# A change to a kernel

A Trainium2 kernel in raw Bass. Each change is traced through the code before it is run; then its result is given, and at the end why.

## The inputs

From the reference program:

~~~python
kernel_name = 'mk_xattn_seq_d2_seqx_r2_f9e0b3'
~~~

The reference program's inputs, by name, type and shape:

~~~text
x: float32 [64, 256, 512]
ctx_512: float32 [64, 256, 256]
L0_xattn_Wq: float32 [512, 512]
L0_xattn_bq: float32 [512]
L0_xattn_Wk: float32 [256, 512]
L0_xattn_bk: float32 [512]
L0_xattn_Wv: float32 [256, 512]
L0_xattn_bv: float32 [512]
L0_xattn_Wo: float32 [512, 512]
L0_xattn_bo: float32 [512]
L1_xattn_Wq: float32 [512, 512]
L1_xattn_bq: float32 [512]
L1_xattn_Wk: float32 [256, 512]
L1_xattn_bk: float32 [512]
L1_xattn_Wv: float32 [256, 512]
L1_xattn_bv: float32 [512]
L1_xattn_gamma: float32 [512]
L1_xattn_beta: float32 [512]
~~~

## The kernel

This version passes the check below. Parts that the changes do not touch are left out, as marked.

~~~python
import concourse.bass as bass
from concourse import mybir
from contextlib import ExitStack
P = 128
NSEQ, S, D, L = 64, 256, 512, 256
H = 512
PAIRS = NSEQ // 2
DT, LT, HT, ST = D // P, L // P, H // P, S // P
# ... lines 9 to 17 stand in the diff
SC_FRONT = ["S0a", "S0b"]
class Ring:
    def __init__(self, front, body):
        self.front, self.body = front, body
        self.last = [n for n in body if n not in front or n in ("G2", "G3")]
# ... lines 23 to 26 left out
    def number(self, name, i, last=False):
        if i is None:
            return self.index(name, i, last)
        return i * len(self.body) + (len(self.front) + self.index(name, i, last))
    def bank(self, name, i, last=False):
        return self.index(name, i, last) % 2
TP, PJ, SC, OT = (Ring(TP_FRONT, TP_BODY), Ring(PJ_FRONT, PJ_BODY), Ring(SC_FRONT, SC_BODY),
                  Ring([], OT_BODY))
def build(nc, x, ctxt, Wq0, bq0, Wk0, Wv0, bv0, Wo0, bo0, Wq1, Wk1, bk1, Wv1, bv1, gamma, beta, out):
# ... lines 36 to 38 left out
    c_v = ctxt.rearrange("(n s) (p q) d -> n p s (q d)", s=2, q=ST)
    o_v = out.rearrange("(n s) (p q) d -> n p s (q d)", s=2, q=ST)
    with ExitStack() as stack:
        def sb(name, shape, dt=f32):
            return stack.enter_context(nc.sbuf_tensor(name, shape, dt))
        def split(name, shape):
            return [sb(name + "_hi", shape, f32r), sb(name + "_lo", shape, f32r)]
        def sem(name):
            return stack.enter_context(nc.semaphore(name))
        ident = sb("ident", [P, P])
        A0 = split("A0", [P, DT, L])
# ... lines 50 to 57 stand in the diff
        bv1_b = sb("bv1_b", [P, D])
        gamma_b = sb("gamma_b", [P, D])
        beta_b = sb("beta_b", [P, D])
        bcol = sb("bcol", [P, 3, HT])
        half = sb("half", [P, 2 * ST])
        X = sb("X", [P, 2 * ST, D])
        R = [sb(f"R{n}", [P, 2 * ST, D]) for n in range(2)]
        Y = sb("Y", [P, 2 * ST, D])
        C = sb("C", [P, 2 * ST, L])
# ... lines 67 to 71 left out
        E0 = sb("E0", [P, 2 * ST, S])
        PT = split("PT", [P, 2, ST, S])
        PcT = split("PcT", [P, 2, LT, S])
        yT = split("yT", [P, 2, DT, S])
# ... lines 76 to 85 stand in the diff
        ve, rstd, nmu, nmr = (sb(n, [P, 4]) for n in ("ve", "rstd", "nmu", "nmr"))
        bank = [stack.enter_context(nc.psum_tensor(f"bank{n}", [P, 512], f32)) for n in range(8)]
        tp_bank, pj_bank, sc_bank, ot_bank = bank[0:2], bank[2:4], bank[4:6], bank[6:8]
        w_in = [sem(f"w_in{n}") for n in range(7)]
        b_in = sem("b_in")
        const_set = sem("const_set")
        su_full = sem("su_full")
        su_act, su_dve = sem("su_act"), sem("su_dve")
        x_in, c_in, y_out = sem("x_in"), sem("c_in"), sem("y_out")
        tp_full, tp_hi, tp_free = sem("tp_full"), sem("tp_hi"), sem("tp_free")
        pj_full, pj_hi, pj_free = sem("pj_full"), sem("pj_hi"), sem("pj_free")
        sc_full, sc_free = sem("sc_full"), sem("sc_free")
        ot_full, ot_free = sem("ot_full"), sem("ot_free")
        neg_max = sem("neg_max")
        rz1_set = sem("rz1_set")
# ... lines 101 to 108 stand in the diff
        Y_mul = sem("Y_mul")
# ... lines 110 to 122 stand in the diff
        block = stack.enter_context(nc.Block())
        def fp(ap):
            return ap.bitcast(f32)
        @block.sync
        def _(sp):
            def rows(a):
                return a.rearrange("(t p) n -> p t n", p=P)
            sp.dma_start(WqN, rows(Wq0)).then_inc(w_in[0], 16)
# ... lines 131 to 142 stand in the diff
                first = isinstance(n, int) and n == 1
                sp.wait_ge(tp_full, TP.number("cT1", None if first else n - 2) + 1)
                sp.wait_ge(Cs_set, n)
                sp.dma_start(C[:, :, :].rearrange("p (s q) l -> p s (q l)", s=2), c_v[n]).then_inc(c_in, 16)
                sp.wait_ge(R_set, n)
                sp.dma_start(X[:, :, :].rearrange("p (s q) d -> p s (q d)", s=2), x_v[n]).then_inc(x_in, 16)
            def store(i):
# ... lines 150 to 167 stand in the diff
                for n, s in enumerate(src):
                    last = nc.tensor.transpose(dst[:, n * P:(n + 1) * P], s, ident[:, :])
                return last
            pe.wait_ge(const_set, 2)
            pe.wait_ge(w_in[0], 16)
            for h in range(HT):
                transposes(bank[h], [WqN[:, d, h::HT] for d in range(DT)]).then_inc(su_full, 1)
            pe.wait_ge(w_in[1], 16)
            for h in range(0, HT, 2):
                transposes(bank[4 + h // 2], [WkN[:, l, k::HT] for k in (h, h + 1)
                                              for l in range(LT)]).then_inc(su_full, 1)
            pe.wait_ge(w_in[2], 16)
            for h in range(0, HT, 2):
                transposes(bank[6 + h // 2], [WvN[:, l, k::HT] for k in (h, h + 1)
                                              for l in range(LT)]).then_inc(su_full, 1)
            pe.wait_ge(su_act, 4)
            pe.wait_ge(su_dve, 3)
# ... lines 185 to 191 left out
            pe.wait_ge(b_in, 7 * 16)
# ... lines 193 to 208 left out
            pe.wait_ge(su_dve, 10)
            pe.wait_ge(w_in[4], 16)
            for h in range(HT):
                transposes(bank[h], [WqN[:, d, h::HT] for d in range(DT)]).then_inc(su_full, 1)
            pe.wait_ge(w_in[5], 16)
            for h in range(0, HT, 2):
                transposes(bank[4 + h // 2], [WkN[:, l, k::HT] for k in (h, h + 1)
                                              for l in range(LT)]).then_inc(su_full, 1)
            pe.wait_ge(su_act, 11)
            pe.wait_ge(su_dve, 12)
# ... lines 219 to 221 left out
                                            start=(h == 0), stop=(h == HT - 1))
            last.then_inc(su_full, 1)
            for d in range(DT):
                for h in range(HT):
# ... lines 226 to 232 stand in the diff
                    pe.wait_ge(free, k - 1)
            def tp(name, i, last, src):
                take(TP, name, i, last, tp_free)
                transposes(tp_bank[TP.bank(name, i, last)], src).then_inc(tp_full, 1)
            def tp_ready(name, i, last):
                pe.wait_ge(tp_free, TP.number(name, i, last) + 1)
            def pj_ready(name, i, last):
                pe.wait_ge(pj_free, PJ.number(name, i, last) + 1)
            def cT_(l, i):
                tp(f"cT{l}", i, False, [C[:, r, l * P:(l + 1) * P] for r in range(4)])
            def xT_(d, i):
                tp(f"xT{d}", i, False, [X[:, r, d * P:(d + 1) * P] for r in range(4)])
            def u_(l, i):
                take(PJ, f"u{l}", i, False, pj_free)
                product(pj_bank[PJ.bank(f"u{l}", i)][:, :], lambda a, t: A0[a][:, t, l * P:(l + 1) * P],
                        lambda b, t: xT[b][:, t, :], DT).then_inc(pj_full, 1)
            def G_(d, i, last):
                take(PJ, f"G{d}", i, last, pj_free)
                product(pj_bank[PJ.bank(f"G{d}", i, last)][:, :],
                        lambda a, t: A1T[a][:, t, d * P:(d + 1) * P],
                        lambda b, t: cT[b][:, t, :], LT).then_inc(pj_full, 1)
# ... lines 254 to 269 left out
            def Pc_(s, i, last, par):
                name = "P" + "ab"[s]
                tp_ready("PT" + "ab"[s], i, last)
                if s == 0:
                    pe.wait_ge(Cs_set, i + 1)
                take(PJ, name, i, last, pj_free)
                for l in range(LT):
                    done = product(pj_bank[PJ.bank(name, i, last)][:, l * S:(l + 1) * S],
                                   lambda a, t: Cs[par][a][:, 2 * s + t, l * P:(l + 1) * P],
                                   lambda b, t: PT[b][:, s, t, :], ST)
                done.then_inc(pj_full, 1)
            def out_(r, i, last):
                s, q = divmod(r, ST)
                if q == 0:
                    pj_ready("P" + "ab"[s], i, last)
                take(OT, f"out{r}", i, last, ot_free)
                product(ot_bank[OT.bank(f"out{r}", i)][:, :], lambda a, t: PcT[a][:, s, t, q * P:(q + 1) * P],
                        lambda b, t: Bv[b][:, t, :], LT).then_inc(ot_full, 1)
            def yT_(s, n, i, last):
                pe.wait_ge(ot_free, OT.number(f"out{2 * s + 1}", i, last) + 1)
                tp(f"yT{'ab'[s]}{n}", i, last, [R_(i, last)[:, 2 * s + q, d * P:(d + 1) * P]
                                                for d in (2 * n, 2 * n + 1) for q in range(ST)])
            def S1_(s, i, last):
# ... lines 293 to 297 left out
                for m in range(ST):
                    c = s * S + m * P
                    done = product(sc_bank[SC.bank(name, i, last)][:, m * S:(m + 1) * S],
                                   lambda a, t: G[a][:, t, c:c + P],
                                   lambda b, t: yT[b][:, s, t, :], DT)
                done.then_inc(sc_full, 1)
            def wc_(s, i, last, par):
                name = "w" + "ab"[s]
                pe.wait_ge(w_lo, 2 * i + (s + 1))
                take(PJ, name, i, last, pj_free)
                for l in range(LT):
                    done = product(pj_bank[PJ.bank(name, i, last)][:, l * S:(l + 1) * S],
                                   lambda a, t: Cs[par][a][:, 2 * s + t, l * P:(l + 1) * P],
                                   lambda b, t: w[b][:, s, t, :], ST)
# ... lines 312 to 332 stand in the diff
            pe.wait_ge(c_in, 16)
            cT_(0, None)
            cT_(1, None)
# ... lines 336 to 346 left out
            def body(i, par, last):
                R_now[0] = R[par]
                PT_(0, i, last)
# ... lines 350 to 398 stand in the diff
            body(1, 1, False)
            with pe.Fori(1, PAIRS // 2 - 1) as j:
                body(2 * j, 0, False)
                body(2 * j + 1, 1, False)
# ... lines 403 to 405 left out
        def _(act):
            def copy(dst, src, **kw):
                return nc.scalar.activation(dst, src, ACT.Copy, **kw)
            for n, v in enumerate((bq0, bv0, bk1)):
                act.dma_start(bcol[:, n, :], v.rearrange("(p t) -> p t", p=P)).then_inc(b_in, 16)
            for dst, v in ((c1_b, bo0), (bv1_b, bv1), (gamma_b, gamma), (beta_b, beta)):
                act.dma_start(dst[:, :], v.rearrange("(a n) -> a n", a=1).to_broadcast([P, D])
                              ).then_inc(b_in, 16)
            for h in range(HT):
                act.wait_ge(su_full, h + 1)
                copy(WqT[:, h, :], bank[h][:, :]).then_inc(su_act, 1)
            act.wait_ge(su_full, 10)
            for n in range(2):
                copy(A0[0][:, 2 * n:2 * n + 2, :], bank[n][:, :].rearrange("p (a b) -> p a b", a=2),
                     scale=SCALE).then_inc(su_act, 1)
            act.wait_ge(su_full, 12)
            copy(Bv[0][:, 0, :], bank[4][:, :])
            copy(Bv[0][:, 1, :], bank[5][:, :]).then_inc(su_act, 1)
            for h in range(HT):
                act.wait_ge(su_full, 14 + h)
                copy(WqT[:, h, :], bank[h][:, :]).then_inc(su_act, 1)
            act.wait_ge(w_in[6], 16)
            copy(V1[0][:, :, :], WvN).then_inc(su_act, 1)
# ... lines 429 to 438 stand in the diff
                src = pj_bank[PJ.bank(name, i, last)][:, :]
                if bias is None:
# ... lines 441 to 450 stand in the diff
                                                sc_bank[SC.bank(name, i, last)][:, q * S:(q + 1) * S],
                                                ACT.Exp, bias=nmax[:, r:r + 1], accum_out=Z[:, r:r + 1])
                done.then_inc(sc_free, 1)
            def w_(s, i):
                act.wait_ge(rz1_set, 2 * i + (s + 1))
                for m in range(ST):
                    r = 2 * s + m
# ... lines 458 to 473 stand in the diff
                    if not (isinstance(i, int) and i == 0):
                        act.wait_ge(y_out, 16 * i)
                nc.scalar.activation(Y[:, r, :], R[par][:, r, :], ACT.Identity, bias=nmr[:, r:r + 1],
                                     scale=rstd[:, r:r + 1]).then_inc(Y_set, 1)
            def context(i, par):
                act.wait_ge(c_in, 16 * i + 16)
                if not (isinstance(i, int) and i < 2):
                    act.wait_ge(pj_full, PJ.number("wb", i - 2) + 1)
                copy(Cs[par][0][:, :, :], C[:, :, :]).then_inc(Cs_hi, 1)
            def cT_(l, i):
                tp(f"cT{l}", i, False, cT[0][:, l, :])
            def xT_(d, i):
                tp(f"xT{d}", i, False, xT[0][:, d, :])
            def u_(l, i):
                pj(f"u{l}", i, False, uT[0][:, l, :], c0[:, l:l + 1])
            def G_(d, i, last):
# ... lines 490 to 497 stand in the diff
                xT_(d, None)
            u_(0, None)
# ... lines 500 to 549 stand in the diff
                body(2 * j, 0, False)
                body(2 * j + 1, 1, False)
            body(PAIRS - 2, 0, False)
            body(PAIRS - 1, 1, True)
            for r in range(4):
                normalise(r, PAIRS - 1, 1)
        @block.vector
        def _(dve):
# ... lines 558 to 563 stand in the diff
                nc.vector.tensor_copy(WkT[:, h:h + 2, :], bank[4 + h // 2][:, :].rearrange(
# ... lines 565 to 571 stand in the diff
                dve.wait_ge(su_full, 7 + h // 2)
                nc.vector.tensor_copy(WvT[:, h:h + 2, :], bank[6 + h // 2][:, :].rearrange(
                    "p (a b) -> p a b", a=2)).then_inc(su_dve, 1)
            for n in range(2):
                dve.wait_ge(su_act, 5 + n)
                nc.vector.scalar_tensor_tensor(
                    A0[1][:, 2 * n:2 * n + 2, :].rearrange("p a b -> p (a b)"), bank[n][:, :], SCALE,
                    fp(A0[0][:, 2 * n:2 * n + 2, :].rearrange("p a b -> p (a b)")),
                    ALU.mult, ALU.subtract).then_inc(su_dve, 1)
            dve.wait_ge(su_full, 11)
            nc.vector.tensor_scalar(c0[:, :], bank[2][:, 0:LT], SCALE, None, ALU.mult).then_inc(su_dve, 1)
            dve.wait_ge(su_act, 7)
            minus(Bv[1][:, 0, :], bank[4][:, :], Bv[0][:, 0, :])
            minus(Bv[1][:, 1, :], bank[5][:, :], Bv[0][:, 1, :]).then_inc(su_dve, 1)
            dve.wait_ge(su_full, 13)
            nc.vector.tensor_tensor(c1_b[:, :], bank[3][:, :], c1_b[:, :], ALU.add).then_inc(su_dve, 1)
            for h in range(0, HT, 2):
                dve.wait_ge(su_full, 18 + h // 2)
                nc.vector.tensor_copy(WkT[:, h:h + 2, :], bank[4 + h // 2][:, :].rearrange(
                    "p (a b) -> p a b", a=2)).then_inc(su_dve, 1)
            dve.wait_ge(su_act, 12)
            minus(V1[1][:, :, :], WvN, V1[0][:, :, :]).then_inc(su_dve, 1)
            for l in range(LT):
                dve.wait_ge(su_act, 13 + l)
                nc.vector.scalar_tensor_tensor(A1T[1][:, l, :], bank[6 + l][:, :], SCALE,
                                               fp(A1T[0][:, l, :]), ALU.mult, ALU.subtract
# ... lines 598 to 605 stand in the diff
            def pj(name, i, last, dst, hi, bias=None):
                dve.wait_ge(pj_hi, PJ.number(name, i, last) + 1)
                src = pj_bank[PJ.bank(name, i, last)][:, :]
                if bias is None:
                    minus(dst, src, hi).then_inc(pj_free, 1)
                else:
                    nc.vector.scalar_tensor_tensor(dst, src, bias, fp(hi), ALU.add, ALU.subtract
                                                   ).then_inc(pj_free, 1)
            def maxima(layer, s, i, last):
                name = f"S{layer}" + "ab"[s]
                dve.wait_ge(sc_full, SC.number(name, i, last) + 1)
                nmax = nmax0 if layer == 0 else nmax1
                nc.vector.tensor_reduce(nmax[:, 2 * s:2 * s + 2],
                                        sc_bank[SC.bank(name, i, last)][:, :].rearrange("p (a b) -> p a b", a=ST),
                                        AX.X, ALU.max, negate=True).then_inc(neg_max, 1)
            def cT_(l, i):
                tp(f"cT{l}", i, False, cT[1][:, l, :], cT[0][:, l, :])
            def xT_(d, i):
                tp(f"xT{d}", i, False, xT[1][:, d, :], xT[0][:, d, :])
            def u_(l, i):
                pj(f"u{l}", i, False, uT[1][:, l, :], uT[0][:, l, :], c0[:, l:l + 1])
            def G_(d, i, last):
# ... lines 628 to 633 stand in the diff
            def x1(r, i, last, par):
# ... lines 635 to 643 stand in the diff
                                               ).then_inc(ot_free, 1)
            def w_inv(s, i, last):
                dve.wait_ge(sc_free, SC.number("S1" + "ab"[s], i, last) + 1)
                nc.vector.reciprocal(rz1[:, 2 * s:2 * s + 2], Z1[:, 2 * s:2 * s + 2]).then_inc(rz1_set, 1)
            def w_(s, i):
                dve.wait_ge(w_hi, 2 * i + (s + 1))
                for m in range(ST):
                    r = 2 * s + m
                    done = nc.vector.scalar_tensor_tensor(w[1][:, s, m, :], E1[:, r, :], rz1[:, r:r + 1],
                                                          fp(w[0][:, s, m, :]), ALU.mult, ALU.subtract)
# ... lines 654 to 674 stand in the diff
                nc.vector.tensor_scalar(nmu[:, :], msum[:, :, 0], -0.5, None, ALU.mult).then_inc(mv_set, 1)
            for l in range(LT):
                cT_(l, None)
            for d in range(DT):
                xT_(d, None)
            u_(0, None)
            u_(1, None)
            G_(0, None, False)
# ... lines 683 to 736 stand in the diff
            pool.wait_ge(const_set, 1)
            nc.gpsimd.affine_select(out=ident[:, :], in_=ident[:, :], compare_op=ALU.not_equal, fill=1.0,
                                    base=0, pattern=[[-1, P]], channel_multiplier=1).then_inc(const_set, 1)
            def context(i, par):
                pool.wait_ge(Cs_hi, i + 1)
                nc.gpsimd.tensor_tensor(Cs[par][1][:, :, :], C[:, :, :], fp(Cs[par][0][:, :, :]),
                                        ALU.subtract).then_inc(Cs_set, 1)
            def residual(i, par, first=False):
                pool.wait_ge(tp_full, TP.number("xT3", None if first else i - 1) + 1)
                if not (isinstance(i, int) and i < 2):
                    pool.wait_ge(Y_set, 4 * i - 4)
# ... lines 748 to 758 stand in the diff
                pool.wait_ge(norm_step, i + 1)
                nc.gpsimd.tensor_tensor(nmr[:, :], nmu[:, :], rstd[:, :], ALU.mult).then_inc(norm_set, 1)
            def finish(i):
                for r in range(5):
                    if r < 4:
                        pool.wait_ge(Y_set, 4 * i + (r + 1))
                        nc.gpsimd.tensor_tensor(Y[:, r, :], Y[:, r, :], gamma_b[:, :], ALU.mult
                                                ).then_inc(Y_mul, 1)
                    if r > 0:
                        pool.wait_ge(Y_mul, 4 * i + r)
                        done = nc.gpsimd.tensor_tensor(Y[:, r - 1, :], Y[:, r - 1, :], beta_b[:, :], ALU.add)
                done.then_inc(Y_done, 1)
            def body(i, par, first=False):
# ... lines 772 to 782 stand in the diff
            with pool.Fori(1, PAIRS // 2 - 1) as j:
# ... lines 784 to 794 stand in the diff
def kernel(**inputs):
    import numpy as _np
    import concourse.bacc as _bacc
# ... lines 798 to 809 left out
~~~

## The check

Each version is built for the chip and then run in the instruction-level simulator with its race detector on. The run must end, and the outputs must be finite and agree with the reference within bounds. A version can fail by a data race, a semaphore race, a deadlock, NaN or inf, wrong values, a read of memory that it has not written, or a refusal by the build. The simulator fills memory that was never written with NaN and refuses most reads of bytes that still belong to an earlier tile.

## Change 1, to the kernel above

~~~diff
--- before.py
+++ after.py
@@ -9,9 +9,10 @@
 W = 2 * S
 SCALE = float(H) ** -0.5
 EPS = 1e-6
-TP_BODY = ["PTa", "PTb", "cT0", "cT1", "xT0", "xT1", "xT2", "xT3", "yTa0", "yTa1", "yTb0", "yTb1"]
+TP_BODY = ["PTa", "PTb", "cT0", "cT1", "xT0", "xT1", "xT2", "xT3", "yTa0", "yTa1", "yTb0", "yTb1",
+           "sa", "sb"]
 PJ_BODY = ["G2", "G3", "Pa", "Pb", "u0", "u1", "wa", "G0", "wb", "G1"]
-SC_BODY = ["S1a", "S1b", "S0a", "S0b", "sa", "sb"]
+SC_BODY = ["S1a", "S0a", "S1b", "S0b"]
 OT_BODY = ["out0", "out1", "out2", "out3", "pred0", "pred1", "pred2", "pred3"]
 TP_FRONT = ["cT0", "cT1", "xT0", "xT1", "xT2", "xT3"]
 PJ_FRONT = ["u0", "u1", "G0", "G1"]
@@ -50,8 +51,10 @@
         Bv = split("Bv", [P, LT, D])
         A1T = split("A1T", [P, LT, D])
         V1 = split("V1", [P, LT, D])
-        ones = sb("ones", [P, 2], f32r)
+        pick = sb("pick", [P, P], f32r)
+        pick_f = sb("pick_f", [P, P])
         ones_f = sb("ones_f", [P, P])
+        bvK = sb("bvK", [P, D], f32r)
         c0 = sb("c0", [P, LT])
         g1 = sb("g1", [P, DT])
         c1_b = sb("c1_b", [P, D])
@@ -76,10 +79,9 @@
         E1 = sb("E1", [P, 2 * ST, S])
         w = split("w", [P, 2, ST, S])
         wcT = split("wcT", [P, 2, LT, S])
-        sbv = sb("sbv", [P, 2, D])
+        srow = sb("srow", [P, 2, S], f32r)
         nmax0, Z0, rz0 = sb("nmax0", [P, 4]), sb("Z0", [P, 4]), sb("rz0", [P, 4])
         nmax1, Z1, rz1 = sb("nmax1", [P, 4]), sb("Z1", [P, 4]), sb("rz1", [P, 4])
-        s_sb = sb("s_sb", [P, 4])
         stats = sb("stats", [P, 4, 6])
         msum = sb("msum", [P, 4, 2])
         mdif, msq, vin = (sb(n, [P, 4]) for n in ("mdif", "msq", "vin"))
@@ -101,8 +103,6 @@
         w_hi, w_lo = sem("w_hi"), sem("w_lo")
         Cs_set = sem("Cs_set")
         R_set = sem("R_set")
-        sbv_set = sem("sbv_set")
-        R_sbv = sem("R_sbv")
         mv_set = sem("mv_set")
         norm_set = sem("norm_set")
         Y_set = sem("Y_set")
@@ -110,13 +110,14 @@
         Y_done = sem("Y_done")
         Cs_hi = sem("Cs_hi")
         norm_step = sem("norm_step")
-        dve_step = sem("dve_step")
+        rz0_set = sem("rz0_set")
+        ln_step = sem("ln_step")
         XS = X[:, :, :].rearrange("p a b -> p (a b)")
         WqN = R[0][:, :, :]
         WqT = R[1][:, :, :]
         WkN = E0[:, :, :].rearrange("p a b -> p (a b)").rearrange("p (t n) -> p t n", t=LT)
         WkT = E1[:, :, :]
-        WvN = sbv[:, :, :]
+        WvN = C[:, :, :].rearrange("p a b -> p (a b)").rearrange("p (t n) -> p t n", t=LT)
         WvT = XS[:, 0:HT * L].rearrange("p (t n) -> p t n", t=HT)
         WoN = Y[:, :, :]
         bvw = XS[:, HT * L:HT * L + HT * P].rearrange("p (t n) -> p t n", t=HT)
@@ -131,12 +132,13 @@
             sp.dma_start(WkN, rows(Wk0)).then_inc(w_in[1], 16)
             sp.dma_start(WvN, rows(Wv0)).then_inc(w_in[2], 16)
             sp.dma_start(WoN, Wo0.rearrange("(p t) n -> p t n", p=P)).then_inc(w_in[3], 16)
-            sp.dma_start(C[:, :, :].rearrange("p (s q) l -> p s (q l)", s=2), c_v[0]).then_inc(c_in, 16)
             sp.wait_ge(su_full, 6)
             sp.dma_start(WqN, rows(Wq1)).then_inc(w_in[4], 16)
             sp.dma_start(WkN, rows(Wk1)).then_inc(w_in[5], 16)
             sp.wait_ge(su_full, 8)
             sp.dma_start(WvN, rows(Wv1)).then_inc(w_in[6], 16)
+            sp.wait_ge(su_dve, 13)
+            sp.dma_start(C[:, :, :].rearrange("p (s q) l -> p s (q l)", s=2), c_v[0]).then_inc(c_in, 16)
             sp.wait_ge(su_full, 13)
             sp.dma_start(X[:, :, :].rearrange("p (s q) d -> p s (q d)", s=2), x_v[0]).then_inc(x_in, 16)
             def load(n):
@@ -150,18 +152,19 @@
                 sp.wait_ge(Y_done, i + 1)
                 sp.dma_start(o_v[i], Y[:, :, :].rearrange("p (s q) d -> p s (q d)", s=2)).then_inc(y_out, 16)
             load(1)
-            with sp.Fori(2, PAIRS) as n:
+            load(2)
+            with sp.Fori(3, PAIRS) as n:
                 load(n)
-                store(n - 2)
-            store(PAIRS - 2)
-            store(PAIRS - 1)
+                store(n - 3)
+            for n in range(PAIRS - 3, PAIRS):
+                store(n)
             sp.wait_ge(y_out, 16 * PAIRS)
         @block.tensor
         def _(pe):
-            def product(dst, stat, mov, k):
+            def product(dst, stat, mov, k, first=True):
                 for t in range(k):
                     for n, (a, b) in enumerate(((0, 0), (0, 1), (1, 0))):
-                        last = nc.tensor.matmul(dst, stat(a, t), mov(b, t), start=(t == 0 and n == 0),
+                        last = nc.tensor.matmul(dst, stat(a, t), mov(b, t), start=(first and t == 0 and n == 0),
                                                 stop=(t == k - 1 and n == 2))
                 return last
             def transposes(dst, src):
@@ -226,7 +229,7 @@
                     last = nc.tensor.matmul(bank[5][:, d:d + 1], WqT[:, h, d * P:(d + 1) * P],
                                             bcol[:, 2, h:h + 1], start=(h == 0), stop=(h == HT - 1))
             last.then_inc(su_full, 1)
-            pe.wait_ge(su_dve, 16)
+            pe.wait_ge(su_dve, 17)
             def take(ring, name, i, last, free):
                 k = ring.number(name, i, last)
                 if not (isinstance(k, int) and k < 2):
@@ -312,21 +315,23 @@
                 done.then_inc(pj_full, 1)
             def s_(s, i, last):
                 name = "s" + "ab"[s]
-                take(SC, name, i, last, sc_free)
-                for q in range(ST):
-                    for t in range(ST):
-                        for a in range(2):
-                            done = nc.tensor.matmul(sc_bank[SC.bank(name, i, last)][:, 2 * q:2 * q + 2],
-                                                    w[a][:, s, t, q * P:(q + 1) * P], ones[:, :],
-                                                    start=(t == 0 and a == 0), stop=(t == ST - 1 and a == 1))
-                done.then_inc(sc_full, 1)
+                take(TP, name, i, last, tp_free)
+                dst = tp_bank[TP.bank(name, i, last)][:, 0:S]
+                for t in range(ST):
+                    for b in range(2):
+                        done = nc.tensor.matmul(dst, pick[:, :], w[b][:, s, t, :], start=(t == 0 and b == 0),
+                                                stop=(t == ST - 1 and b == 1))
+                done.then_inc(tp_full, 1)
             def pred_(r, i, last):
                 s, q = divmod(r, ST)
                 if q == 0:
                     pj_ready("w" + "ab"[s], i, last)
+                    tp_ready("s" + "ab"[s], i, last)
                 take(OT, f"pred{r}", i, last, ot_free)
-                product(ot_bank[OT.bank(f"pred{r}", i)][:, :], lambda a, t: wcT[a][:, s, t, q * P:(q + 1) * P],
-                        lambda b, t: V1[b][:, t, :], LT).then_inc(ot_full, 1)
+                dst = ot_bank[OT.bank(f"pred{r}", i)][:, :]
+                nc.tensor.matmul(dst, srow[:, s, q * P:(q + 1) * P], bvK[:, :], start=True, stop=False)
+                product(dst, lambda a, t: wcT[a][:, s, t, q * P:(q + 1) * P],
+                        lambda b, t: V1[b][:, t, :], LT, first=False).then_inc(ot_full, 1)
             R_now = [None]
             def R_(i, last):
                 return R_now[0]
@@ -350,49 +355,42 @@
                 G_(2, i, last)
                 PT_(1, i, last)
                 G_(3, i, last)
-                Pc_(0, i, last, par)
                 if not last:
                     pe.wait_ge(c_in, 16 * i + 32)
                     cT_(0, i)
+                Pc_(0, i, last, par)
+                if not last:
+                    cT_(1, i)
                 Pc_(1, i, last, par)
                 if not last:
-                    cT_(1, i)
-                out_(0, i, last)
-                if not last:
                     pe.wait_ge(x_in, 16 * i + 32)
-                    xT_(0, i)
-                out_(1, i, last)
-                if not last:
-                    xT_(1, i)
-                out_(2, i, last)
-                if not last:
-                    xT_(2, i)
-                out_(3, i, last)
-                if not last:
-                    xT_(3, i)
+                for r in range(4):
+                    if not last:
+                        xT_(r, i)
+                    out_(r, i, last)
                 yT_(0, 0, i, last)
                 if not last:
                     tp_ready("xT3", i, last)
                     u_(0, i)
                 yT_(0, 1, i, last)
+                if not last:
+                    u_(1, i)
                 yT_(1, 0, i, last)
-                if not last:
-                    u_(1, i)
+                S1_(0, i, last)
                 yT_(1, 1, i, last)
-                S1_(0, i, last)
-                S1_(1, i, last)
                 if not last:
                     pj_ready("u1", i, last)
                     S0_(0, i)
+                S1_(1, i, last)
+                wc_(0, i, last, par)
+                if not last:
                     S0_(1, i)
-                wc_(0, i, last, par)
-                if not last:
                     G_(0, i, last)
                 s_(0, i, last)
                 wc_(1, i, last, par)
+                s_(1, i, last)
                 if not last:
                     G_(1, i, last)
-                s_(1, i, last)
                 for r in range(4):
                     pred_(r, i, last)
             body(0, 0, False)
@@ -429,10 +427,10 @@
             act.wait_ge(su_full, 20)
             for l in range(LT):
                 copy(A1T[0][:, l, :], bank[6 + l][:, :], scale=SCALE).then_inc(su_act, 1)
-            def tp(name, i, last, dst):
+            def tp(name, i, last, dst, cols=slice(0, 512)):
                 k = TP.number(name, i, last)
                 act.wait_ge(tp_full, k + 1)
-                copy(dst, tp_bank[TP.bank(name, i, last)][:, :]).then_inc(tp_hi, 1)
+                copy(dst, tp_bank[TP.bank(name, i, last)][:, cols]).then_inc(tp_hi, 1)
             def pj(name, i, last, dst, bias=None):
                 k = PJ.number(name, i, last)
                 act.wait_ge(pj_full, k + 1)
@@ -441,10 +439,10 @@
                     copy(dst, src).then_inc(pj_hi, 1)
                 else:
                     nc.scalar.activation(dst, src, ACT.Identity, bias=bias).then_inc(pj_hi, 1)
-            def exps(layer, s, i, last, count):
+            def exps(layer, s, i, last):
                 name = f"S{layer}" + "ab"[s]
                 E, Z, nmax = (E0, Z0, nmax0) if layer == 0 else (E1, Z1, nmax1)
-                act.wait_ge(neg_max, count)
+                act.wait_ge(neg_max, SC.number(name, i, last) + 1)
                 for q in range(ST):
                     r = 2 * s + q
                     done = nc.scalar.activation(E[:, r, :],
@@ -458,16 +456,7 @@
                     done = copy(w[0][:, s, m, :], E1[:, r, :], scale=rz1[:, r:r + 1])
                 done.then_inc(w_hi, 1)
             def s_(s, i, last):
-                name = "s" + "ab"[s]
-                act.wait_ge(sc_full, SC.number(name, i, last) + 1)
-                copy(s_sb[:, 2 * s:2 * s + 2], sc_bank[SC.bank(name, i, last)][:, 0:2 * ST:2]
-                     ).then_inc(sc_free, 1)
-                act.wait_ge(sc_free, SC.number(name, i, last) + 1)
-                for q in range(ST):
-                    r = 2 * s + q
-                    if not (isinstance(i, int) and i == 0 and r < 2):
-                        act.wait_ge(R_sbv, 4 * i + (r - 1))
-                    copy(sbv[:, q, :], bv1_b[:, :], scale=s_sb[:, r:r + 1]).then_inc(sbv_set, 1)
+                tp("s" + "ab"[s], i, last, srow[:, s, :], slice(0, S))
             def normalise(r, i, par):
                 if r == 0:
                     act.wait_ge(norm_set, i + 1)
@@ -490,8 +479,15 @@
                 pj(f"G{d}", i, last, G[0][:, d, :], g1[:, d:d + 1])
             def flat(t, s):
                 return t[:, s, :, :].rearrange("p a b -> p (a b)")
+            def yT_(s, n, i, last):
+                tp(f"yT{'ab'[s]}{n}", i, last, yT[0][:, s, 2 * n:2 * n + 2, :].rearrange("p a b -> p (a b)"))
+            act.wait_ge(b_in, 7 * 16)
+            for r in (0, 32):
+                copy(bvK[r:r + 1, :], bv1_b[r:r + 1, :])
+            copy(w[0][64:65, :, :, :].rearrange("p a b c -> p (a b c)")[:, 0:D], bv1_b[64:65, :]
+                 ).then_inc(su_act, 1)
             context(0, 0)
-            act.wait_ge(su_dve, 16)
+            act.wait_ge(su_dve, 17)
             for l in range(LT):
                 cT_(l, None)
             for d in range(DT):
@@ -500,50 +496,52 @@
             u_(1, None)
             G_(0, None, False)
             G_(1, None, False)
-            exps(0, 0, None, False, 1)
-            exps(0, 1, None, False, 2)
+            exps(0, 0, None, False)
+            exps(0, 1, None, False)
             def body(i, par, last, first=False):
-                nm = 4 * i + 2
                 tp("PTa", i, last, flat(PT[0], 0))
                 G_(2, i, last)
                 tp("PTb", i, last, flat(PT[0], 1))
-                if not last:
+                G_(3, i, last)
+                if not last:
+                    cT_(0, i)
+                pj("Pa", i, last, flat(PcT[0], 0))
+                if not last:
+                    cT_(1, i)
                     context(i + 1, 1 - par)
-                G_(3, i, last)
-                pj("Pa", i, last, flat(PcT[0], 0))
-                if not last:
-                    cT_(0, i)
                 pj("Pb", i, last, flat(PcT[0], 1))
                 if not last:
-                    cT_(1, i)
-                for r in range(4):
-                    if not last:
-                        xT_(r, i)
-                    if not first:
-                        normalise(r, i - 1, 1 - par)
-                tp("yTa0", i, last, yT[0][:, 0, 0:2, :].rearrange("p a b -> p (a b)"))
+                    for d in range(DT):
+                        xT_(d, i)
+                yT_(0, 0, i, last)
                 if not last:
                     u_(0, i)
-                tp("yTa1", i, last, yT[0][:, 0, 2:4, :].rearrange("p a b -> p (a b)"))
-                tp("yTb0", i, last, yT[0][:, 1, 0:2, :].rearrange("p a b -> p (a b)"))
+                yT_(0, 1, i, last)
+                if not first:
+                    normalise(0, i - 1, 1 - par)
+                    normalise(1, i - 1, 1 - par)
                 if not last:
                     u_(1, i)
-                tp("yTb1", i, last, yT[0][:, 1, 2:4, :].rearrange("p a b -> p (a b)"))
-                exps(1, 0, i, last, nm + 1)
+                yT_(1, 0, i, last)
+                if not first:
+                    normalise(2, i - 1, 1 - par)
+                    normalise(3, i - 1, 1 - par)
+                yT_(1, 1, i, last)
+                exps(1, 0, i, last)
                 w_(0, i)
-                exps(1, 1, i, last, nm + 2)
+                if not last:
+                    exps(0, 0, i, last)
+                exps(1, 1, i, last)
                 w_(1, i)
-                if not last:
-                    exps(0, 0, i, last, nm + 3)
                 pj("wa", i, last, flat(wcT[0], 0))
                 if not last:
-                    exps(0, 1, i, last, nm + 4)
+                    exps(0, 1, i, last)
                     G_(0, i, last)
                 s_(0, i, last)
                 pj("wb", i, last, flat(wcT[0], 1))
+                s_(1, i, last)
                 if not last:
                     G_(1, i, last)
-                s_(1, i, last)
             body(0, 0, False, True)
             body(1, 1, False)
             with act.Fori(1, PAIRS // 2 - 1) as j:
@@ -558,6 +556,10 @@
             def minus(dst, src, hi):
                 return nc.vector.tensor_tensor(dst, src, fp(hi), ALU.subtract)
             nc.vector.memset(half[:, :], -0.5)
+            for c in (0, 32, 64):
+                nc.vector.memset(pick_f[:, c:c + 1], 1.0)
+                nc.vector.memset(pick_f[:, c + 1:c + 32 if c < 64 else P], 0.0)
+            nc.vector.memset(fp(bvK[:, :]), 0.0)
             nc.vector.memset(ones_f[:, :], 1.0).then_inc(su_dve, 1)
             for h in range(0, HT, 2):
                 dve.wait_ge(su_full, 5 + h // 2)
@@ -565,7 +567,7 @@
                     "p (a b) -> p a b", a=2)).then_inc(su_dve, 1)
             dve.wait_ge(b_in, 7 * 16)
             dve.wait_ge(su_dve, 1)
-            nc.vector.tensor_copy(ones[:, :], ones_f[:, 0:2])
+            nc.vector.tensor_copy(pick[:, :], pick_f[:, :])
             for h in range(HT):
                 nc.vector.tensor_scalar(bvw[:, h, :], ones_f[:, :], bcol[:, 1, h:h + 1], None, ALU.mult)
             for h in range(0, HT, 2):
@@ -598,8 +600,11 @@
                                                ).then_inc(su_dve, 1)
             dve.wait_ge(su_full, 21)
             nc.vector.tensor_scalar(g1[:, :], bank[5][:, 0:DT], SCALE, None, ALU.mult).then_inc(su_dve, 1)
-            dve.wait_ge(su_dve, 16)
-            steps = [0]
+            dve.wait_ge(su_act, 15)
+            nc.vector.tensor_tensor(bvK[64:65, :], bv1_b[64:65, :],
+                                    fp(w[0][64:65, :, :, :].rearrange("p a b c -> p (a b c)")[:, 0:D]),
+                                    ALU.subtract).then_inc(su_dve, 1)
+            dve.wait_ge(su_dve, 17)
             def tp(name, i, last, dst, hi):
                 dve.wait_ge(tp_hi, TP.number(name, i, last) + 1)
                 minus(dst, tp_bank[TP.bank(name, i, last)][:, :], hi).then_inc(tp_free, 1)
@@ -628,6 +633,11 @@
                 pj(f"G{d}", i, last, G[1][:, d, :], G[0][:, d, :], g1[:, d:d + 1])
             def flat(t, s):
                 return t[:, s, :, :].rearrange("p a b -> p (a b)")
+            def s_(s, i, last):
+                name = "s" + "ab"[s]
+                dve.wait_ge(tp_hi, TP.number(name, i, last) + 1)
+                minus(srow[32:33, s, :], tp_bank[TP.bank(name, i, last)][32:33, 0:S], srow[32:33, s, :]
+                      ).then_inc(tp_free, 1)
             def yT_(s, n, i, last):
                 tp(f"yT{'ab'[s]}{n}", i, last, *[yT[a][:, s, 2 * n:2 * n + 2, :].rearrange(
                     "p a b -> p (a b)") for a in (1, 0)])
@@ -635,9 +645,9 @@
                 if r == 0:
                     sums = SC.number("S0b", None) if isinstance(i, int) and i == 0 else SC.number("S0b", i - 1)
                     dve.wait_ge(sc_free, sums + 1)
-                    nc.vector.reciprocal(rz0[:, :], Z0[:, :]).then_inc(dve_step, 1)
+                    nc.vector.reciprocal(rz0[:, :], Z0[:, :]).then_inc(rz0_set, 1)
                     dve.wait_ge(R_set, i + 1)
-                    dve.wait_ge(dve_step, 7 * i + 1)
+                    dve.wait_ge(rz0_set, i + 1)
                 dve.wait_ge(ot_full, OT.number(f"out{r}", i, last) + 1)
                 nc.vector.scalar_tensor_tensor(R[par][:, r, :], ot_bank[OT.bank(f"out{r}", i)][:, :],
                                                rz0[:, r:r + 1], R[par][:, r, :], ALU.mult, ALU.add
@@ -654,21 +664,22 @@
                 done.then_inc(w_lo, 1)
             def x2(r, i, last, par):
                 dve.wait_ge(ot_full, OT.number(f"pred{r}", i, last) + 1)
-                dve.wait_ge(R_sbv, 4 * i + (r + 1))
                 nc.vector.tensor_tensor(R[par][:, r, :], ot_bank[OT.bank(f"pred{r}", i)][:, :],
                                         R[par][:, r, :], ALU.add).then_inc(ot_free, 1)
-                dve.wait_ge(ot_free, OT.number(f"pred{r}", i, last) + 1)
-                nc.vector.bn_stats(stats[:, r, :], R[par][:, r, :]).then_inc(dve_step, 1)
+            def statistics(r, i, par):
+                if r == 0:
+                    dve.wait_ge(ot_free, 8 * i + 8)
+                nc.vector.bn_stats(stats[:, r, :], R[par][:, r, :]).then_inc(ln_step, 1)
             def variances(i):
-                dve.wait_ge(dve_step, 7 * i + 5)
+                dve.wait_ge(ln_step, 6 * i + 4)
                 nc.vector.tensor_tensor(msum[:, :, :], stats[:, :, 1:3], stats[:, :, 4:6], ALU.add)
                 nc.vector.tensor_tensor(mdif[:, :], stats[:, :, 1], stats[:, :, 4], ALU.subtract
-                                        ).then_inc(dve_step, 1)
-                dve.wait_ge(dve_step, 7 * i + 6)
+                                        ).then_inc(ln_step, 1)
+                dve.wait_ge(ln_step, 6 * i + 5)
                 nc.vector.scalar_tensor_tensor(msq[:, :], mdif[:, :], 0.25, mdif[:, :], ALU.mult, ALU.mult)
                 nc.vector.tensor_scalar(vin[:, :], msum[:, :, 1], 1.0 / D, EPS, ALU.mult, ALU.add
-                                        ).then_inc(dve_step, 1)
-                dve.wait_ge(dve_step, 7 * i + 7)
+                                        ).then_inc(ln_step, 1)
+                dve.wait_ge(ln_step, 6 * i + 6)
                 if not (isinstance(i, int) and i == 0):
                     dve.wait_ge(norm_set, i)
                 nc.vector.tensor_tensor(ve[:, :], vin[:, :], msq[:, :], ALU.add)
@@ -683,54 +694,62 @@
             G_(1, None, False)
             maxima(0, 0, None, False)
             maxima(0, 1, None, False)
-            def body(i, par, last):
+            def body(i, par, last, first=False):
                 tp("PTa", i, last, flat(PT[1], 0), flat(PT[0], 0))
                 G_(2, i, last)
                 tp("PTb", i, last, flat(PT[1], 1), flat(PT[0], 1))
                 G_(3, i, last)
+                if not last:
+                    cT_(0, i)
                 pj("Pa", i, last, flat(PcT[1], 0), flat(PcT[0], 0))
                 if not last:
-                    cT_(0, i)
+                    cT_(1, i)
                 pj("Pb", i, last, flat(PcT[1], 1), flat(PcT[0], 1))
-                if not last:
-                    cT_(1, i)
                 for r in range(4):
-                    x1(r, i, last, par)
+                    if not first:
+                        statistics(r, i - 1, 1 - par)
                     if not last:
                         xT_(r, i)
+                    x1(r, i, last, par)
                 yT_(0, 0, i, last)
+                if not first:
+                    variances(i - 1)
                 if not last:
                     u_(0, i)
                 yT_(0, 1, i, last)
+                if not last:
+                    u_(1, i)
                 yT_(1, 0, i, last)
-                if not last:
-                    u_(1, i)
+                maxima(1, 0, i, last)
                 yT_(1, 1, i, last)
-                maxima(1, 0, i, last)
+                if not last:
+                    maxima(0, 0, i, last)
                 w_inv(0, i, last)
                 w_(0, i)
                 maxima(1, 1, i, last)
                 w_inv(1, i, last)
                 w_(1, i)
-                if not last:
-                    maxima(0, 0, i, last)
+                pj("wa", i, last, flat(wcT[1], 0), flat(wcT[0], 0))
+                if not last:
                     maxima(0, 1, i, last)
-                pj("wa", i, last, flat(wcT[1], 0), flat(wcT[0], 0))
-                if not last:
                     G_(0, i, last)
+                s_(0, i, last)
                 pj("wb", i, last, flat(wcT[1], 1), flat(wcT[0], 1))
+                s_(1, i, last)
                 if not last:
                     G_(1, i, last)
                 for r in range(4):
                     x2(r, i, last, par)
-                variances(i)
-            body(0, 0, False)
+            body(0, 0, False, True)
             body(1, 1, False)
             with dve.Fori(1, PAIRS // 2 - 1) as j:
                 body(2 * j, 0, False)
                 body(2 * j + 1, 1, False)
             body(PAIRS - 2, 0, False)
             body(PAIRS - 1, 1, True)
+            for r in range(4):
+                statistics(r, PAIRS - 1, 1)
+            variances(PAIRS - 1)
         @block.gpsimd
         def _(pool):
             nc.gpsimd.memset(ident[:, :], 0.0).then_inc(const_set, 1)
@@ -748,11 +767,6 @@
                 for r in range(4):
                     done = nc.gpsimd.tensor_tensor(R[par][:, r, :], X[:, r, :], c1_b[:, :], ALU.add)
                 done.then_inc(R_set, 1)
-            def add_sbv(i, par):
-                for r in range(4):
-                    pool.wait_ge(sbv_set, 4 * i + (r + 1))
-                    nc.gpsimd.tensor_tensor(R[par][:, r, :], R[par][:, r, :], sbv[:, r % 2, :], ALU.add
-                                            ).then_inc(R_sbv, 1)
             def scales(i):
                 pool.wait_ge(mv_set, i + 1)
                 nc.gpsimd.tensor_tensor(rstd[:, :], ve[:, :], half[:, :], ALU.pow).then_inc(norm_step, 1)
@@ -772,11 +786,11 @@
                 context(i + 1, 1 - par)
                 if not first:
                     scales(i - 1)
+                residual(i + 1, 1 - par)
+                if not first:
                     finish(i - 1)
-                residual(i + 1, 1 - par)
-                add_sbv(i, par)
             context(0, 0)
-            pool.wait_ge(su_dve, 16)
+            pool.wait_ge(su_dve, 10)
             residual(0, 0, True)
             body(0, 0, True)
             body(1, 1)
@@ -784,11 +798,9 @@
                 body(2 * j, 0)
                 body(2 * j + 1, 1)
             body(PAIRS - 2, 0)
-            scales(PAIRS - 2)
-            finish(PAIRS - 2)
-            add_sbv(PAIRS - 1, 1)
-            scales(PAIRS - 1)
-            finish(PAIRS - 1)
+            for i in (PAIRS - 2, PAIRS - 1):
+                scales(i)
+                finish(i)
 _INS = ["x", "ctx_512", "L0_xattn_Wq", "L0_xattn_bq", "L0_xattn_Wk", "L0_xattn_Wv", "L0_xattn_bv",
         "L0_xattn_Wo", "L0_xattn_bo", "L1_xattn_Wq", "L1_xattn_Wk", "L1_xattn_bk", "L1_xattn_Wv",
         "L1_xattn_bv", "L1_xattn_gamma", "L1_xattn_beta"]
~~~

### Trace

1. Hunks in order.
 - The TP ring gains sa and sb. The SC ring becomes S1a, S0a, S1b, S0b.
 - `ones` becomes `pick`/`pick_f`, and `bvK` is new. `sbv` and `s_sb` go, `srow` comes.
 - `sbv_set`, `R_sbv` and `dve_step` go. `rz0_set` and `ln_step` come.
 - `WvN` now aliases C. The first C load moves behind `su_dve` 13.
 - Stores lag loads by three.
 - `product` gains `first`. `s_` writes a TP bank, and `pred_` starts with a bias matmul.
 - PE, ACT and DVE bodies are reordered.
 - `exps` waits by ring number. ACT and DVE fill `bvK`.
 - Statistics and variances move one body later.
 - Pool runs residual before finish, and `add_sbv` goes.

2. Setup counts. `su_dve`: memset 1, WkT 3, WvT 5, A0 7, c0 8, Bv 9, c1_b 10, WkT 12, V1 13, A1T 15, g1 16, bvK 17. `su_act`: 4, 6, 7, 11, 12, 14, then the new copy at 15. `dve.wait_ge(su_act, 15)` and the three waits for 17 agree. Pool waits 10, which is exactly c1_b, the only setup product residual needs. R[0], which held WqN, is guarded by `tp_full` of the front xT3, and PE issues that after 17.

3. C as WvN: 4*256 = 1024 elements, viewed as 2 x 512. Wv0 is transposed by `su_full` 8, then Wv1 lands. ACT reads it (`su_act` 12), then DVE reads it (`su_dve` 13). The chunk 0 load waits for 13, so nothing overwrites live weights. Does anything before 13 need chunk 0? ACT's `context(0, 0)` stands after its su_act 15 increment, and PE's `c_in` wait comes after 17. No cycle.

4. `pick_f` columns: ones at 0, 32, 64; zeros at 1:32, 33:64, 65:128. All 128 are written. The tensor_copy follows `dve.wait_ge(su_dve, 1)`, whose increment sits on a later memset of the same FIFO engine. `pick` is therefore complete.

5. `bvK`: DVE zeroes it through `fp(...)`, ahead of the su_dve 1 increment. ACT writes rows 0 and 32 after waiting su_full 10 and more, which PE posts only after `pe.wait_ge(su_dve, 3)`. Row 64 is bv1 minus its rounded value, taken from w[0] row 64; that scratch is written by ACT and counted at 15. ACT overwrites w[0] only after 17. Start partitions 32 and 64 are quadrant starts, and both DVE inputs start at 64. Is a float32 memset into an f32r tensor legal when matmul reads it? The Trainium skill does not say. Its bit pattern is zero, exact in either form, so a value fault is excluded; a builder check on the producer's dtype stays an unsettled risk.

6. Bias arithmetic. `s_` gives sum over p of pick[p,m]*w[p,q]: the row sum at m = 0, 32, 64 and zero elsewhere. ACT rounds it into all rows of `srow`. DVE replaces row 32 by the remainder, in place, after `tp_hi`. The matmul sums s_hi*bv_hi + s_lo*bv_hi + s_hi*bv_lo, the same three terms as `product`. The first matmul has `start=True` over 512 columns, the next have start False, and only the final one stops. Accumulation is right. The old sbv addition is gone, so the bias is counted once.

7. `srow` lifetime. pred waits `tp_ready("s..")`, hence DVE's row 32 too. ACT rewrites it in trip i+1 after `tp_full` of s, which PE issues after pred of trip i. PE matmuls complete in program order, so the read is over.

8. TP order. PE: PTa, PTb, cT0, cT1, xT0..3, yTa0, yTa1, yTb0, yTb1, sa, sb. ACT and DVE match. Body 14 and front 6 are even, so banks alternate. Last: PTa, PTb, four yT, sa, sb = 8, numbers 31*14+6 onward, bank parity intact. PJ: G2, G3, Pa, Pb, u0, u1, wa, G0, wb, G1 on all three engines. SC: number 4i+2+index; DVE maxima and ACT exps both go S1a, S0a, S1b, S0b. In the last trip only S1a, S1b, at 126 and 127. The neg_max waits agree: body 0 gives 3, 4, 5, 6.

9. Possible cycle late in a body. PE S1b needs S1a freed; ACT exps(1,0) needs only maxima(1,0), which precedes DVE yTb1. DVE maxima(0,0) needs PE S0a, whose u1 was freed earlier. Then w_inv(0), w_hi, w_lo release wc_(0). PE S0_(1) needs S0a freed, and ACT does that before exps(1,1). wa, G0, sa, wb, sb, G1 follow on each side. The chain advances. Lines 293 to 297, the waits of S1_, are left out; DVE has handled yTa1 before S1_(0)'s consumer needs it, so a wait on that half is satisfiable.

10. Early part. DVE does statistics(r, i-1), xT_(r), x1(r); PE does xT_(r), out_(r). xT2 needs xT0 free, out2 needs x1(0), and both come in order. `statistics` at r 0 waits 8(i-1)+8, all of x2. `ln_step` advances 4+1+1 = 6 per trip, with waits 6i+4, +5, +6. The constants fit.

11. R reuse, trip i=1: residual(2) writes R[0] after Y_set 4, that is all normalise(0). Those follow norm_set 1, mv_set 1 and statistics(0). Pool runs scales(0) before residual(2), so no circle. rstd/nmr rewriting: scales(1) comes after finish(0), which waited for Y_set 4. nmu and ve wait `norm_set`. Closed by those waits.

12. Stores. load(3) needs cT1 of body 1, Cs_set 3, R_set 3; then store(0). normalise(1), in ACT body 2, waits y_out 16, and everything load(3) needs belongs to body 1. Middle trip: load(i+2) depends on body i, and normalise(i) lies in body i+1. The loop ends with load(31) and store(28); 29, 30, 31 follow. Pool's tail does scales(30), finish(30), scales(31), finish(31), in step with ACT's body 31 and final normalises.

13. Context: Cs[1-par] is rewritten after `pj_full` of wb(i-1), its last reader; s_ reads only w. w[0] is rewritten after ACT has handled s of the previous trip. Z0 and nmax0 are rewritten after x1's `sc_free` wait on S0b. G columns 0 and 1 are rewritten after both S1. cT is replaced after G3 on PE. All close.

14. Space: growth is 512+512+2048+2048 minus 4096, 16 and 8, about 1000 bytes. The allocations behind lines 67 to 71 are left out, so no full total can be formed; growth is small.

15. No ordering or arithmetic fault is found. The riskiest new access is the in-place row 32 rewrite of `srow` read by pred, closed by `tp_ready("s" + "ab"[s], i, last)`. The remaining doubt is the fp memset of `bvK` at build time and the hidden lines. The version is expected to pass.

Verdict before the run: it passes the check (chance of passing: 77 in 100).

### Result

The version passed the check.

## Why change 1 passed

A near version failed with a data race:

~~~text
RaceCondition: Single-core race (core 0)
WRITE(pick) without proper synchronization with prior op WRITE(pick) which is DVE instruction #7, but this WRITE is only synchronized with DVE instructions through #4.
Prior Instruction I-3135 : DVE TensorCopy wait:S[su_dve]>=1 out=[dt.float32r@pick_set:[[128, 128], [1, 128]]] in=[dt.float32@pick_f_set:[[128, 128], [1, 128]]] 
Current Instruction I-3136 : DVE TensorCopy out=[dt.float32r@pick_set:[[128, 128], [1, 1]]] in=[dt.float32@ones_f_set:[[128, 128], [1, 1]]] 
~~~

From that version to this one:

~~~diff
--- before.py
+++ after.py
@@ -557,5 +557,7 @@
                 return nc.vector.tensor_tensor(dst, src, fp(hi), ALU.subtract)
             nc.vector.memset(half[:, :], -0.5)
-            nc.vector.memset(pick_f[:, :], 0.0)
+            for c in (0, 32, 64):
+                nc.vector.memset(pick_f[:, c:c + 1], 1.0)
+                nc.vector.memset(pick_f[:, c + 1:c + 32 if c < 64 else P], 0.0)
             nc.vector.memset(fp(bvK[:, :]), 0.0)
             nc.vector.memset(ones_f[:, :], 1.0).then_inc(su_dve, 1)
@@ -567,6 +569,4 @@
             dve.wait_ge(su_dve, 1)
             nc.vector.tensor_copy(pick[:, :], pick_f[:, :])
-            for c in (0, 32, 64):
-                nc.vector.tensor_copy(pick[:, c:c + 1], ones_f[:, 0:1])
             for h in range(HT):
                 nc.vector.tensor_scalar(bvw[:, h, :], ones_f[:, :], bcol[:, 1, h:h + 1], None, ALU.mult)
~~~

The easiest place to break was the building of `pick`. DVE now writes it once, with `nc.vector.tensor_copy(pick[:, :], pick_f[:, :])`. The ones are placed earlier in `pick_f` by memsets on disjoint columns: 0, 1:32, 32, 33:64, 64, 65:128. No byte of `pick` or `pick_f` is written twice, and `dve.wait_ge(su_dve, 1)` orders the memsets before the copy reads them.

The near version copied zeros over all of `pick`, then wrote column 0 again with `nc.vector.tensor_copy(pick[:, c:c + 1], ones_f[:, 0:1])` and no wait between. The message names that pair, I-3135 and I-3136. In its order, four memsets come first, two `WkT` copies are #5 and #6, and the full copy is #7. The wait on `su_dve` reaches only #4, the `ones_f` memset.

The deciding rule comes from the message: the checker requires a wait or an explicit drain between overlapping writes by two DVE instructions, even though they are on one engine. The Trainium skill's page "VectorE: DVE Perf Modes" says that DRAIN does not make a same-engine read-after-write safe. It gives no measurement for two overlapping writes, so what a chip would do with the near version is not run.

The trace in hindsight. The forecast was right. Step 4 decided it: it lists the six column ranges and the wait on `su_dve`. It asks only whether `pick` is complete, and does not say that the ranges are disjoint or that `pick` has a single write, which is what the near version lacked. Step 9 leaned on the left-out lines of `S1_`, and step 14 could form no full space total. The pass settles, for the build and the simulator, step 5's doubt about the memset through `fp(bvK[:, :])` and the doubt about the hidden lines. It settles nothing about the chip.

To carry over. When a change builds a constant by filling a buffer and then patching parts of it on one engine, check that each byte is written once, or that a wait reaching the first write, or an explicit drain, stands before the second.
